# A change to a kernel

A Trainium2 kernel in raw Bass. Each change is traced through the code before it is run; then its result is given, and at the end why.

## The inputs

From the reference program:

~~~python
kernel_name = 'mk_flamingo_gated_d1_seqx_r8_ed53b6'
~~~

The reference program's inputs, by name, type and shape:

~~~text
x: float32 [32, 64, 256]
ctx_2048: float32 [32, 64, 256]
mask_BxS2_bk0: bool [32, 64]
g_xattn: float32 [1]
g_ffn: float32 [1]
L0_ffn_gate_w: float32 [16, 256]
L0_ffn_w1: float32 [16, 352, 256]
L0_ffn_w2: float32 [16, 256, 176]
L0_ffn_shared_w1: float32 [704, 256]
L0_ffn_shared_w2: float32 [256, 352]
~~~

## The kernel

This version passes the check below. Parts that the changes do not touch are left out, as marked.

~~~python
from contextlib import ExitStack
import concourse.bass as bass
from concourse import mybir
B, S, M, D = 32, 64, 64, 256
P = 128
N = B * S
T = N // P
BT = P // S
KC = D // P
G = 4
NGRP = T // G
GT = G * P
E, I, TOPK = 16, 176, 6
IC = 2
IR = I // IC
SI = 352
SC = -(-SI // P)
W1C = KC * 2 * I
ROW = D + E
U = 4
SLOT_TILES = (TOPK * N + E * (P - 1)) // P
ST = -(-SLOT_TILES // U) * U
EPS = 1e-5
MASKED = -1e30 * D ** 0.5
AHEAD = 3
C_IDENT, C_IOTA, C_TRI, C_K128, C_ID1, C_PAD, C_END = 0, 128, 256, 384, 400, 416, 417
HOT = 4
def srows(c):
    return min(P, SI - c * P)
def sparse_block(nc, x, ctx_n, ctx_t, mask, gates, gate_w, w1, w1s, w2, w2s, consts, sel, out):
    f32, f32r, f16 = mybir.dt.float32, mybir.dt.float32r, mybir.dt.float16
    u8, i32, u32 = mybir.dt.uint8, mybir.dt.int32, mybir.dt.uint32
    ALU, ACT, AX = mybir.AluOpType, mybir.ActivationFunctionType, mybir.AxisListType
    rows_dram = nc.dram_tensor("rows_dram", (N + P, ROW), f32, kind="Internal").ap()
    sums = [nc.dram_tensor(f"sum_{k}", (N + P, D), f32, kind="Internal").ap() for k in "xy"]
    with ExitStack() as stack:
        def sem(name):
            return stack.enter_context(nc.semaphore(name))
        def allocator(s):
            return lambda name, shape, dt=f32: s.enter_context(nc.sbuf_tensor(name, shape, dt))
# ... lines 41 to 44 left out
        rows = sb("rows", [P, G, ROW])
# ... lines 46 to 62 left out
        RAWC = max(W1C, SC * D)
# ... lines 64 to 74 left out
        x_in = sb("x_in", [P, 2, G, D])
# ... lines 76 to 83 left out
        act_s = sb("act_s", [P, 2, GT])
        hsh, hsl = sb("hsh", [P, SC, GT], f32r), sb("hsl", [P, SC, GT], f32r)
        zero = sb("zero", [P, ROW])
        first.close()
        HOT_BYTES = 2 * HOT * TOPK * (P + 2 * ST)
# ... lines 89 to 106 left out
        bank = stack.enter_context(nc.psum_tensor("bank", [P, 8, 512], f32))
        xnT_ps = bank[:, 0:2, :].rearrange("p b (t c n) -> p (b t) c n", t=2, c=KC)
        read_ps = bank[:, 0:2, :].rearrange("p b (t n) -> p (b t) n", t=2)
        score_ps = bank[:, 2, :].rearrange("p (t n) -> p t n", t=G)
        x2T_ps = bank[:, 3, :].rearrange("p (t c n) -> p t c n", t=2, c=KC)
        logit_ps = bank[:, 3, 0:G * E].rearrange("p (t e) -> p t e", t=G)
        outs_ps = bank[:, 3, :].rearrange("p (t n) -> p t n", t=2)
        gate_ps, up_ps = [bank[:, 4, :], bank[:, 6, :]], [bank[:, 5, :], bank[:, 7, :]]
# ... lines 115 to 119 left out
        consts_in, x_arrived, ctx_arrived = sem("consts_in"), sem("x_arrived"), sem("ctx_arrived")
        raw_in = [sem(f"raw_in_{k}") for k in range(4)]
        raw2_in = [sem(f"raw2_in_{k}") for k in range(2)]
        x2_stored, rows_stored, pads_stored = sem("x2_stored"), sem("rows_stored"), sem("pads_stored")
# ... lines 124 to 127 left out
        high_made, low_made = sem("high_made"), sem("low_made")
        gather_ids_made, scatter_ids_made = sem("gather_ids_made"), sem("scatter_ids_made")
        dma_allowed = sem("dma_allowed")
        high2_made, low2_made = sem("high2_made"), sem("low2_made")
        moments_made, rstd_made = sem("moments_made"), sem("rstd_made")
        xn_made, xnT_done, xnT_made = sem("xn_made"), sem("xnT_done"), sem("xnT_made")
        scored, max_made, exp_made = sem("scored"), sem("max_made"), sem("exp_made")
        probsT_done, probsT_made, readout_done = sem("probsT_done"), sem("probsT_made"), sem("readout_done")
        x2n_made = sem("x2n_made")
        x2T_done, xTh_made, xTl_made = sem("x2T_done"), sem("xTh_made"), sem("xTl_made")
        logits_done, logits_shifted, route_exp, weights_made = (
            sem("logits_done"), sem("logits_shifted"), sem("route_exp"), sem("weights_made"))
        s_up_done, s_tanh_made, s_act_made, s_high_made, s_low_made = (
            sem("s_up_done"), sem("s_tanh_made"), sem("s_act_made"), sem("s_high_made"), sem("s_low_made"))
# ... lines 142 to 158 left out
        identity = const[:, C_IDENT:C_IDENT + P]
        def wait(eng, s, value):
            if not (isinstance(value, int) and value <= 0):
                eng.wait_ge(s, value)
        def groups(eng, body):
            body(0)
            with eng.Fori(1, NGRP - 1) as n:
                body(n)
        def slot_tiles(eng, step, turn=None):
            turn = turn or (lambda i: None)
            for i in range(2):
                experts = turn(i)
                for k in range(U):
                    step(i * U + k, k, i, experts)
            with eng.Fori(2, ST // U - 1) as i:
                experts = turn(i)
                for k in range(U):
                    step(i * U + k, k, i, experts)
            experts = turn(ST // U - 1)
            for j in range(ST - U, ST + AHEAD):
                step(j, j % U, j // U, experts)
        turns_made = [0]
        def turn_experts(eng, i, before):
            first = i - before
            turns_made[0] += 1
            regs = [eng.alloc_register(f"expert_{turns_made[0]}_{q}") for q in range((1 + before) * U)]
            eng.load(regs, tile_expert[0:1, bass.ds(first * U, len(regs))])
            return {q - before * U: bass.RuntimeValue.of_register_unchecked(reg, min_val=0, max_val=E - 1)
                    for q, reg in enumerate(regs)}
        def high2(act, q):
            act.wait_ge(raw2_in[q % 2], 16 * (q // 2 + 1))
            nc.scalar.copy(W2h[:, 2 * q:2 * q + 2, :, :].rearrange("p e c n -> p (e c n)"),
                           raw2[:, q % 2, :, :].rearrange("p e n -> p (e n)")).then_inc(high2_made, 1)
        @block.sync
        def _(sp):
            def load_x(g):
                wait(sp, moments_made, 2 * g - 1)
                wait(sp, x2_stored, (g - 1) * 16)
                sp.dma_start(x_in[:, g % 2, :, :],
                             x[bass.ds(g * GT, GT), :].rearrange("(t p) d -> p t d", p=P)).then_inc(x_arrived, 16)
            def load_ctx(g):
                wait(sp, moments_made, 2 * g)
                sp.dma_start(ctxT_in[:, :, :, :], ctx_t[:, bass.ds(g * G, G), :, :]).then_inc(ctx_arrived, 16)
                sp.dma_start(ctx_in[:, :, :], ctx_n[bass.ds(g * GT, GT), :].rearrange("(t p) d -> p t d", p=P)
                             ).then_inc(ctx_arrived, 16)
            def load_piece(k, src, cols, made):
                wait(sp, low_made, made)
                sp.dma_start(raw[:, k, 0:cols], src).then_inc(raw_in[k], 16)
            def store_x2(g):
                sp.wait_ge(moments_made, 2 * g + 2)
                sp.dma_start(sums[0][bass.ds(g * GT, GT), :].rearrange("(t p) d -> p t d", p=P),
                             x_in[:, g % 2, :, :]).then_inc(x2_stored, 16)
            def store_rows(g):
                sp.wait_ge(weights_made, g + 1)
                sp.dma_start(rows_dram[bass.ds(g * GT, GT), :].rearrange("(t p) d -> p t d", p=P),
                             rows[:, :, :]).then_inc(rows_stored, 16)
            def store_shared(g, h):
                sp.wait_ge(s_out_made, 2 * g + h + 1)
                sp.dma_start(sums[1][bass.ds(g * GT + h * 2 * P, 2 * P), :].rearrange("(t p) d -> p t d", p=P),
                             y[:, 2 * h:2 * h + 2, :]).then_inc(shared_stored[h], 16)
            load_x(0)
            for dst, src in ((const[:, :], consts), (mask_words[:, :, :], mask), (selector[:, :], sel),
                             (gates_in[:, :], gates), (raw_gate[:, :, :], gate_w)):
                sp.dma_start(dst, src).then_inc(consts_in, 16)
            load_ctx(0)
            load_piece(0, w1s[:, 0, :], 2 * SI, 0)
            load_piece(1, w1s[:, 1, :], 2 * SI, 0)
            load_piece(2, w2s[:, :], SC * D, 0)
            load_x(1)
            for k in range(4):
                load_piece((3 + k) % 4, w1[k, :, :], W1C, k)
            sp.wait_ge(zero_made, 1)
# ... lines 231 to 233 left out
            store_x2(0)
            load_ctx(1)
            def body(n):
                store_rows(n)
                for k in range(4):
                    sp.wait_ge(low_made, n * 4 + 4 + k)
                    sp.dma_start(raw[:, (3 + k) % 4, 0:W1C], w1[n * 4 + 4 + k, :, :]).then_inc(raw_in[(3 + k) % 4], 16)
                    if k == 1 and n + 2 < NGRP:
                        load_x(n + 2)
                store_shared(n, 0)
                store_x2(n + 1)
                if n + 2 < NGRP:
                    load_ctx(n + 2)
                store_shared(n, 1)
            for n in range(NGRP - 1):
                body(n)
            store_rows(3)
            store_shared(3, 0)
            store_shared(3, 1)
            sp.wait_ge(s_down_done, 2 * NGRP)
            for q in range(E // 2):
                if q >= 2:
# ... lines 256 to 271 left out
            sp.dma_start(out[(NGRP - 1) * GT:, :].rearrange("(t p) d -> p t d", p=P),
                         part[:, (NGRP - 1) % 2, 0, :, :]).then_inc(out_stored, 16)
            sp.wait_ge(out_stored, 16 * NGRP)
        @block.tensor
        def _(pe):
            def split_product(dst, lh, ll, rh, rl, start, stop):
                nc.tensor.matmul(dst, lh, rh, start=start, stop=False)
                nc.tensor.matmul(dst, lh, rl, start=False, stop=False)
                return nc.tensor.matmul(dst, ll, rh, start=False, stop=stop)
            def transpose_xn(g):
                pe.wait_ge(xn_made, g + 1)
                for t in range(G):
                    for c in range(KC):
                        end = nc.tensor.transpose(xnT_ps[:, t, c, :], xn[:, t, c * P:(c + 1) * P], identity)
                end.then_inc(xnT_done, 1)
            def scores(g):
                pe.wait_ge(ctx_arrived, g * 32 + 32)
                pe.wait_ge(xnT_made, g + 1)
                for t in range(G):
                    nc.tensor.matmul(score_ps[:, t, :], selector_r[:, :],
                                     bias[:, bass.ds(g * G + t, 1), :].rearrange("b t m -> b (t m)"),
                                     start=True, stop=False)
                    for c in range(KC):
                        end = nc.tensor.matmul(score_ps[:, t, :], xnT[:, t, c, :], ctxT_in[:, t, c, :],
                                               start=False, stop=c == KC - 1)
                end.then_inc(scored, 1)
            def transpose_probs(g):
                pe.wait_ge(exp_made, g + 1)
                for t in range(G):
                    end = nc.tensor.transpose(score_ps[:, t, :], probs[:, t, :], identity)
                end.then_inc(probsT_done, 1)
            def readout(g):
                pe.wait_ge(probsT_made, g + 1)
                for t in range(G):
                    end = nc.tensor.matmul(read_ps[:, t, :], probsT[:, t, :], ctx_in[:, t, :], start=True, stop=True)
                end.then_inc(readout_done, 1)
            def transpose_x2n(g, h):
                if h == 0:
                    pe.wait_ge(x2n_made, g + 1)
                    wait(pe, s_out_made, 2 * g)
                else:
                    pe.wait_ge(xTl_made, 2 * g + 1)
                for t in range(2):
                    for c in range(KC):
                        end = nc.tensor.transpose(x2T_ps[:, t, c, :], rows[:, 2 * h + t, c * P:(c + 1) * P], identity)
                end.then_inc(x2T_done, 1)
            def logits(g):
                pe.wait_ge(xTl_made, 2 * g + 2)
                for t in range(G):
                    n = 0
                    for a in (xTh, xTl):
                        for b in (Gh, Gl):
                            for c in range(KC):
                                end = nc.tensor.matmul(logit_ps[:, t, :], a[:, c * GT + t * P:c * GT + (t + 1) * P],
                                                       b[:, c, :], start=n == 0, stop=n == 7)
                                n += 1
                end.then_inc(logits_done, 1)
            def shared_up(g, c):
                pe.wait_ge(xTl_made, 2 * g + 2)
                wait(pe, s_act_made, 3 * g + c - 1)
                r = srows(c)
                for dst, at in ((gate_ps[c % 2], 0), (up_ps[c % 2], SI)):
                    for k in range(KC):
                        a = slice(at + c * P, at + c * P + r)
                        tok = slice(k * GT, (k + 1) * GT)
                        end = split_product(dst[0:r, :], W1sh[:, k, a], W1sl[:, k, a], xTh[:, tok], xTl[:, tok],
                                            k == 0, k == KC - 1)
                end.then_inc(s_up_done, 1)
            def shared_down(g, h):
                pe.wait_ge(s_low_made, 3 * g + 3)
                if h == 0:
                    pe.wait_ge(route_exp, g + 1)
                else:
                    pe.wait_ge(s_out_made, 2 * g + 1)
                for t in range(2):
                    for c in range(SC):
                        r, tok = srows(c), slice((2 * h + t) * P, (2 * h + t + 1) * P)
                        end = split_product(outs_ps[:, t, :], hsh[0:r, c, tok], hsl[0:r, c, tok],
                                            W2sh[0:r, c, :], W2sl[0:r, c, :], c == 0, c == SC - 1)
                end.then_inc(s_down_done, 1)
            pe.wait_ge(consts_in, 16 * 5)
            pe.wait_ge(valid_reduced, 1)
            nc.tensor.matmul(valid_ps, selector[:, :], any_valid[:, :], start=True, stop=True).then_inc(valid_spread, 1)
            transpose_xn(0)
            pe.wait_ge(bias_made, 1)
            pe.wait_ge(gate_parts, 2)
            scores(0)
            transpose_probs(0)
            readout(0)
            pe.wait_ge(valid_made, 1)
            pe.wait_ge(low_made, 3)
            def body(n):
                transpose_x2n(n, 0)
                transpose_x2n(n, 1)
                shared_up(n, 0)
                logits(n)
                transpose_xn(n + 1)
                shared_up(n, 1)
                scores(n + 1)
                shared_up(n, 2)
                transpose_probs(n + 1)
                shared_down(n, 0)
                readout(n + 1)
                shared_down(n, 1)
            groups(pe, body)
            n = NGRP - 1
# ... lines 378 to 382 left out
            pe.wait_ge(routing_consts, 1)
            pe.wait_ge(weights_made, NGRP)
            nc.tensor.matmul(bank[:, 0, 0:(T + 1) * E], ones[:, :], zeros16[:, :], start=True, stop=False)
            nc.tensor.matmul(bank[:, 0, 0:T * E], tri[:, :], chosen[:, :, :].rearrange("p t e -> p (t e)"),
# ... lines 387 to 405 left out
                def transpose_rows(j1, k1, i1):
                    pe.wait_ge(gathered[k1], i1 * 16 + 16)
                    wait(pe, c_xTl_made, j1 - 1)
                    for c in range(KC):
                        end = nc.tensor.transpose(gT_ps[:, k1 % 2, c * P:(c + 1) * P],
                                                  rows[:, k1, c * P:(c + 1) * P], identity)
                    end.then_inc(c_xT_done, 1)
# ... lines 413 to 453 left out
        def _(act):
            def copy_xnT(g):
                act.wait_ge(xnT_done, g + 1)
                nc.scalar.copy(xnT[:, :, :, :].rearrange("p t c n -> p (t c n)"),
                               bank[:, 0:2, :].rearrange("p b n -> p (b n)")).then_inc(xnT_made, 1)
            def exp_scores(g):
                act.wait_ge(max_made, g + 1)
                for t in range(G):
                    end = nc.scalar.activation(probs[:, t, :], score_ps[:, t, :], ACT.Exp, bias=small[:, 1, t:t + 1],
                                               scale=D ** -0.5, accum_out=small[:, 2, t:t + 1])
                end.then_inc(exp_made, 1)
            def copy_probsT(g):
                act.wait_ge(probsT_done, g + 1)
                nc.scalar.copy(probsT[:, :, :].rearrange("p t n -> p (t n)"), bank[:, 2, :]).then_inc(probsT_made, 1)
            def high_x2n(g, h):
                act.wait_ge(x2T_done, 2 * g + h + 1)
                nc.scalar.copy(xTh[:, :].rearrange("p (c t n) -> p t c n", c=KC, t=G)[:, 2 * h:2 * h + 2, :, :],
                               x2T_ps).then_inc(xTh_made, 1)
            def exp_logits(g):
                act.wait_ge(logits_shifted, g + 1)
                nc.scalar.activation(router[:, 0, :, :], router[:, 1, :, :], ACT.Exp).then_inc(route_exp, 1)
            def shared_tanh(g, c):
                act.wait_ge(s_up_done, 3 * g + c + 1)
                wait(act, s_low_made, 3 * g + c - (1 if c else 0))
                r = srows(c)
                nc.scalar.activation(act_s[0:r, c % 2, :], gate_ps[c % 2][0:r, :], ACT.Tanh, scale=0.5
                                     ).then_inc(s_tanh_made, 1)
            def shared_high(g, c):
                act.wait_ge(s_act_made, 3 * g + c + 1)
                if c == 0:
                    wait(act, s_down_done, 2 * g)
                r = srows(c)
                nc.scalar.copy(hsh[0:r, c, :], act_s[0:r, c % 2, :]).then_inc(s_high_made, 1)
            def shared_out(g, h):
                act.wait_ge(s_down_done, 2 * g + h + 1)
                wait(act, shared_stored[h], g * 16)
                nc.scalar.copy(y[:, 2 * h:2 * h + 2, :], outs_ps).then_inc(s_out_made, 1)
            def high(k, dst, cols, value):
                act.wait_ge(raw_in[k], value)
                nc.scalar.copy(dst, raw[:, k, 0:cols]).then_inc(high_made, 1)
            def high_expert(e, k, value):
                high(k, W1h[:, bass.ds(e, 1), :, :].rearrange("p e c n -> p (e c n)"), W1C, value)
# ... lines 496 to 501 left out
            high(1, W1sh[:, 1, :], 2 * SI, 16)
            exp_scores(0)
            copy_probsT(0)
            high(2, W2sh[:, :, :].rearrange("p c n -> p (c n)"), SC * D, 16)
            for k in range(4):
                high_expert(k, (3 + k) % 4, 16 if k == 0 else 32)
            def body(n):
                def expert(k):
                    high_expert(n * 4 + 4 + k, (3 + k) % 4, n * 16 + (32 if k == 0 else 48))
                high_x2n(n, 0)
                high_x2n(n, 1)
                shared_tanh(n, 0)
                shared_high(n, 0)
                copy_xnT(n + 1)
                exp_logits(n)
                expert(0)
                shared_tanh(n, 1)
                shared_high(n, 1)
                exp_scores(n + 1)
                expert(1)
                shared_tanh(n, 2)
                shared_high(n, 2)
                copy_probsT(n + 1)
                expert(2)
                shared_out(n, 0)
                expert(3)
                shared_out(n, 1)
            groups(act, body)
            n = NGRP - 1
# ... lines 531 to 551 left out
            def step(j, k, i, experts):
                static = isinstance(j, int)
                def high_rows(j1, k1):
                    act.wait_ge(c_xT_done, j1 + 1)
                    nc.scalar.copy(xTh[:, (k1 % 2) * 2 * P:(k1 % 2 + 1) * 2 * P], gT_ps[:, k1 % 2, 0:2 * P]
                                   ).then_inc(c_xTh_made, 1)
# ... lines 558 to 569 left out
                if (not static) or 2 <= j <= ST + 1:
# ... lines 571 to 573 left out
                    nc.scalar.copy(y[:, k2, :], y_ps[:, k2 % 2, 0:D]).then_inc(c_y_made, 1)
            act.wait_ge(shared_stored[0], 16 * NGRP)
            act.wait_ge(shared_stored[1], 16 * NGRP)
            slot_tiles(act, step)
        @block.vector
        def _(dve):
            def chained(ins, value):
                ins.then_inc(vector_step, 1)
                dve.wait_ge(vector_step, value)
            def chain_over():
                dve.sem_clear(vector_step)
            def x_tile(g, t):
                return x_in[:, bass.ds(g % 2, 1), t, :].rearrange("p g d -> p (g d)")
            def moments_of(k, g):
                first = 2 if k else 1
                for t in range(G):
                    end = nc.vector.bn_stats(stats[:, k, t, :],
                                             x_tile(g, t))
                chained(end, first)
                for t in range(G):
                    end = nc.vector.bn_aggr(moments[:, k, t, :], stats[:, k, t, :])
                end.then_inc(moments_made, 1)
                chain_over()
            def norm(g, k, dst):
                dve.wait_ge(rstd_made, 2 * g + k + 1)
                for t in range(G):
                    end = nc.vector.tensor_scalar(dst[:, t, 0:D],
                                                  x_tile(g, t),
                                                  moments[:, k, t, 0:1], newton[:, k, 7, t:t + 1],
                                                  ALU.subtract, ALU.mult)
                return end
            def norm_x(g):
                norm(g, 0, xn).then_inc(xn_made, 1)
            def score_max(g):
                dve.wait_ge(scored, g + 1)
                chained(nc.vector.tensor_reduce(out=small[:, 0, :], in_=score_ps, axis=AX.X, op=ALU.max), 1)
                nc.vector.tensor_scalar(small[:, 1, :], small[:, 0, :], -(D ** -0.5), None, ALU.mult
                                        ).then_inc(max_made, 1)
                chain_over()
            def attend(g):
                dve.wait_ge(exp_made, g + 1)
                chained(nc.vector.reciprocal(small[:, 3, :], small[:, 2, :]), 1)
                chained(nc.vector.tensor_tensor(small[:, 4, :], small[:, 3, :], valid_gate[:, bass.ds(g * G, G)],
                                                ALU.mult), 2)
                chain_over()
                dve.wait_ge(readout_done, g + 1)
                for t in range(G):
                    xt = x_tile(g, t)
                    end = nc.vector.scalar_tensor_tensor(out=xt, in0=read_ps[:, t, :], scalar=small[:, 4, t:t + 1],
                                                         in1=xt, op0=ALU.mult, op1=ALU.add)
                chained(end, 1)
                moments_of(1, g)
            def norm_x2(g):
                wait(dve, rows_stored, g * 16)
                norm(g, 1, rows).then_inc(x2n_made, 1)
            def low_x2n(g, h):
                dve.wait_ge(xTh_made, 2 * g + h + 1)
                view = [a.rearrange("p (c t n) -> p t c n", c=KC, t=G)[:, 2 * h:2 * h + 2, :, :]
                        for a in (xTl[:, :], xTh[:, :].bitcast(f32))]
                for t in range(2):
                    end = nc.vector.tensor_tensor(view[0][:, t, :, :], x2T_ps[:, t, :, :], view[1][:, t, :, :],
                                                  ALU.subtract)
                end.then_inc(xTl_made, 1)
            def route(g):
                dve.wait_ge(logits_done, g + 1)
                chained(nc.vector.tensor_reduce(out=rsmall[:, 0, :], in_=logit_ps, axis=AX.X, op=ALU.max), 1)
                nc.vector.tensor_tensor(router[:, 1, :, :], logit_ps,
                                        rsmall[:, 0, :].unsqueeze(2).to_broadcast([P, G, E]), ALU.subtract
                                        ).then_inc(logits_shifted, 1)
                dve.wait_ge(route_exp, g + 1)
                chained(nc.vector.tensor_reduce(out=rsmall[:, 1, :], in_=router[:, 0, :, :], axis=AX.X, op=ALU.add), 2)
                chained(nc.vector.reciprocal(rsmall[:, 2, :], rsmall[:, 1, :]), 3)
                chained(nc.vector.tensor_tensor(router[:, 1, :, :], router[:, 0, :, :],
                                                rsmall[:, 2, :].unsqueeze(2).to_broadcast([P, G, E]), ALU.mult), 4)
                for t in range(G):
                    end = nc.vector.max(out=top8[:, t, :], in_=router[:, 1, t, :])
                chained(end, 5)
                chained(nc.vector.memset(top8[:, :, TOPK:8], -1.0), 6)
                for t in range(G):
                    end = nc.vector.match_replace(out=router[:, 2, t, :], in_to_replace=top8[:, t, :],
                                                  in_values=router[:, 1, t, :], imm_value=-1.0)
                chained(end, 7)
                now = chosen[:, bass.ds(g * G, G), :]
                chained(nc.vector.tensor_scalar(now, router[:, 2, :, :], 0.0, None, ALU.is_lt), 8)
                nc.vector.scalar_tensor_tensor(out=rows[:, :, D:ROW], in0=router[:, 1, :, :], scalar=half_tanh[:, :],
                                               in1=now, op0=ALU.mult, op1=ALU.mult).then_inc(weights_made, 1)
                chain_over()
            def shared_act(g, c):
                r = srows(c)
                a = act_s[0:r, c % 2, :]
                dve.wait_ge(s_tanh_made, 3 * g + c + 1)
                chained(nc.vector.scalar_tensor_tensor(out=a, in0=a, scalar=1.0, in1=gate_ps[c % 2][0:r, :],
                                                       op0=ALU.add, op1=ALU.mult), 1)
                nc.vector.scalar_tensor_tensor(out=a, in0=a, scalar=half_tanh[0:r, :], in1=up_ps[c % 2][0:r, :],
                                               op0=ALU.mult, op1=ALU.mult).then_inc(s_act_made, 1)
                chain_over()
            def one_hots(t):
                if t >= HOT:
                    dve.wait_ge(hot_used, t - HOT + 1)
                for of, number, width in ((hot_slot, slot_no, P), (hot_tile01, tile_no, ST)):
                    end = nc.vector.tensor_tensor(of[:, t % HOT, :, :],
                                                  iota[:, 0:width].unsqueeze(1).to_broadcast([P, TOPK, width]),
                                                  number[:, t, 0:TOPK].unsqueeze(2).to_broadcast([P, TOPK, width]),
                                                  ALU.is_equal)
                end.then_inc(hot_made, 1)
# ... lines 679 to 691 left out
            nc.vector.tensor_scalar(valid_gate[:, :], valid_ps, gate_tanh[:, 0:1], None, ALU.mult
                                    ).then_inc(valid_made, 1)
            norm_x(0)
            score_max(0)
            nc.vector.tensor_copy(iota[:, :], const[:, C_IOTA:C_IOTA + P])
            nc.vector.tensor_copy(tri[:, :], const[:, C_TRI:C_TRI + P])
            nc.vector.memset(ones[:, :], 1.0)
            nc.vector.memset(prefix[:, :, :], 0.0)
            nc.vector.memset(zeros16[:, :], 0.0).then_inc(routing_consts, 1)
            attend(0)
            norm_x2(0)
            def body(n):
                low_x2n(n, 0)
                dve.wait_ge(x_arrived, n * 16 + 32)
                low_x2n(n, 1)
                moments_of(0, n + 1)
                shared_act(n, 0)
                norm_x(n + 1)
                route(n)
                shared_act(n, 1)
                score_max(n + 1)
                shared_act(n, 2)
                attend(n + 1)
                norm_x2(n + 1)
            groups(dve, body)
            n = NGRP - 1
            low_x2n(n, 0)
            low_x2n(n, 1)
            shared_act(n, 0)
            route(n)
            shared_act(n, 1)
            dve.wait_ge(ranked, 1)
            over = wide[:, 0, :].rearrange("p (e k) -> p e k", e=E)
            chained(nc.vector.tensor_tensor(over, rank_ps[:, T, :].unsqueeze(2).to_broadcast([P, E, T]),
                                            const[:, C_K128:C_K128 + T].unsqueeze(1).to_broadcast([P, E, T]),
# ... lines 727 to 754 left out
                                  ).then_inc(places_made, 1)
            chain_over()
            shared_act(n, 2)
            dve.wait_ge(places_made, 1)
            for t in range(T):
                one_hots(t)
            dve.wait_ge(hot_used, T)
            chained(nc.vector.tensor_scalar(wide[:, 0, 0:ST], inverse_ps, 0.0, const[:, C_PAD:C_PAD + 1],
# ... lines 763 to 770 left out
                def low_rows(j1, k1):
                    dve.wait_ge(c_xTh_made, j1 + 1)
                    at = slice((k1 % 2) * 2 * P, (k1 % 2 + 1) * 2 * P)
                    nc.vector.tensor_tensor(xTl[:, at], gT_ps[:, k1 % 2, 0:2 * P], xTh[:, at].bitcast(f32),
                                            ALU.subtract).then_inc(c_xTl_made, 1)
                def ids(ring, j1, k1, made):
                    nc.vector.tensor_copy(ring[:, k1:k1 + 1], slot_ids[:, bass.ds(j1, 1)]).then_inc(made, 1)
# ... lines 778 to 811 left out
        def _(pool):
            def rstd(g, k):
                n = newton[:, k, :, :]
                step = [0]
                def chained(ins):
                    step[0] += 1
                    ins.then_inc(pool_step, 1)
                    pool.wait_ge(pool_step, step[0])
                pool.wait_ge(moments_made, 2 * g + k + 1)
                chained(nc.gpsimd.tensor_tensor(n[:, 0, :], moments[:, k, :, 1], eps[:, :], ALU.add))
                nc.gpsimd.tensor_scalar(n[:, 1, :], n[:, 0, :], -0.5, None, ALU.mult)
                chained(nc.gpsimd.tensor_scalar(n[:, 2, :].bitcast(i32), n[:, 0, :].bitcast(i32), -0.5,
                                                float(0x5f3759df), ALU.mult, ALU.add))
                for src, dst in ((2, 5), (5, 6), (6, 7)):
                    chained(nc.gpsimd.tensor_tensor(n[:, 3, :], n[:, src, :], n[:, src, :], ALU.mult))
                    chained(nc.gpsimd.tensor_tensor(n[:, 4, :], n[:, 3, :], n[:, 1, :], ALU.mult))
                    chained(nc.gpsimd.tensor_scalar(n[:, 3, :], n[:, 4, :], 1.5, None, ALU.add))
                    end = nc.gpsimd.tensor_tensor(n[:, dst, :], n[:, 3, :], n[:, src, :], ALU.mult)
                    if dst < 7:
                        chained(end)
                end.then_inc(rstd_made, 1)
                pool.sem_clear(pool_step)
            def low(dst, k, high, cols, value):
                pool.wait_ge(high_made, value)
                nc.gpsimd.tensor_tensor(dst, raw[:, k, 0:cols], high, ALU.subtract).then_inc(low_made, 1)
            def low_expert(e, k, value):
                low(W1l[:, bass.ds(e, 1), :, :].rearrange("p e c n -> p (e c n)"), k,
                    W1h[:, bass.ds(e, 1), :, :].bitcast(f32).rearrange("p e c n -> p (e c n)"), W1C, value)
            def shared_low(g, c):
                pool.wait_ge(s_high_made, 3 * g + c + 1)
                r = srows(c)
                nc.gpsimd.tensor_tensor(hsl[0:r, c, :], act_s[0:r, c % 2, :], hsh[0:r, c, :].bitcast(f32),
                                        ALU.subtract).then_inc(s_low_made, 1)
            nc.gpsimd.memset(eps[:, :], EPS).then_inc(pool_step, 1)
            pool.wait_ge(pool_step, 1)
            pool.sem_clear(pool_step)
            rstd(0, 0)
            for k in range(2):
                low(W1sl[:, k, :], k, W1sh[:, k, :].bitcast(f32), 2 * SI, k + 1)
            rstd(0, 1)
            low(W2sl[:, :, :].rearrange("p c n -> p (c n)"), 2, W2sh[:, :, :].bitcast(f32).rearrange("p c n -> p (c n)"),
                SC * D, 3)
            for k in range(4):
                low_expert(k, (3 + k) % 4, 4 + k)
            def body(n):
                def expert(k):
                    low_expert(n * 4 + 4 + k, (3 + k) % 4, n * 4 + 8 + k)
                rstd(n + 1, 0)
                shared_low(n, 0)
                expert(0)
                shared_low(n, 1)
                expert(1)
                shared_low(n, 2)
                expert(2)
                rstd(n + 1, 1)
                expert(3)
            groups(pool, body)
            for c in range(SC):
                shared_low(NGRP - 1, c)
            for q in range(E // 2):
                pool.wait_ge(high2_made, q + 1)
                at = slice(2 * q, 2 * q + 2)
                nc.gpsimd.tensor_tensor(W2l[:, at, :, :].rearrange("p e c n -> p (e c n)"),
                                        raw2[:, q % 2, :, :].rearrange("p e n -> p (e n)"),
                                        W2h[:, at, :, :].bitcast(f32).rearrange("p e c n -> p (e c n)"),
                                        ALU.subtract).then_inc(low2_made, 1)
            def no_wait_in_dma():
                pool.sem_inc(dma_allowed, 1)
            def gather(j, k):
                pool.wait_ge(gather_ids_made, j + 1)
                no_wait_in_dma()
                nc.gpsimd.indirect_dma_start(
                    out=rows[:, k, :], out_offset=None, in_=rows_dram,
                    in_offset=bass.IndirectOffsetOnAxis(ap=gather_ids[:, k:k + 1], axis=0),
                    bounds_check=N + P - 1).then_inc(gathered[k], 16)
# ... lines 887 to 911 left out
def kernel(x, ctx_2048, mask_BxS2_bk0, g_xattn, g_ffn, L0_ffn_gate_w, L0_ffn_w1, L0_ffn_w2,
# ... lines 913 to 943 left out
    args = {k: nc.dram_tensor("in_" + k, a.shape, mybir.dt.from_np(a.dtype), kind="ExternalInput").ap()
            for k, a in arrays.items()}
    out = nc.dram_tensor("out", (N, D), mybir.dt.float32, kind="ExternalOutput").ap()
# ... lines 947 to 950 left out
~~~

## The check

Each version is built for the chip and then run in the instruction-level simulator with its race detector on. The run must end, and the outputs must be finite and agree with the reference within bounds. A version can fail by a data race, a semaphore race, a deadlock, NaN or inf, wrong values, a read of memory that it has not written, or a refusal by the build. The simulator fills memory that was never written with NaN and refuses most reads of bytes that still belong to an earlier tile. The race detector takes semaphore waits and drains, with what follows from them, as order. Queue order serves between TensorE's matmuls and transposes, except in the row-tile case below; on another engine it does not order a compute instruction's write after an earlier compute instruction's read, whatever the distance. It also counts as data races, when nothing orders them, two engines on one PSUM bank and 32-partition quadrant, reads included; two matmuls from different row tiles of one tiling mode into one bank and quadrant; and two Pool instructions in which different Q7 cores both read or both write the same 16 partitions, the cores being counted from each operand's start partition. A wait on an engine's compute instruction covers its earlier compute instructions. Most reads of SBUF or PSUM bytes last written under another tensor's name are refused, padding included.

## Change 1, to the kernel above

~~~diff
--- before.py
+++ after.py
@@ -108,7 +108,7 @@
         xnT_ps = bank[:, 0:2, :].rearrange("p b (t c n) -> p (b t) c n", t=2, c=KC)
         read_ps = bank[:, 0:2, :].rearrange("p b (t n) -> p (b t) n", t=2)
         score_ps = bank[:, 2, :].rearrange("p (t n) -> p t n", t=G)
-        x2T_ps = bank[:, 3, :].rearrange("p (t c n) -> p t c n", t=2, c=KC)
+        x2T_ps = [bank[:, b, :].rearrange("p (t c n) -> p t c n", t=2, c=KC) for b in (3, 6)]
         logit_ps = bank[:, 3, 0:G * E].rearrange("p (t e) -> p t e", t=G)
         outs_ps = bank[:, 3, :].rearrange("p (t n) -> p t n", t=2)
         gate_ps, up_ps = [bank[:, 4, :], bank[:, 6, :]], [bank[:, 5, :], bank[:, 7, :]]
@@ -129,7 +129,8 @@
         gather_ids_made, scatter_ids_made = sem("gather_ids_made"), sem("scatter_ids_made")
         dma_allowed = sem("dma_allowed")
         high2_made, low2_made = sem("high2_made"), sem("low2_made")
-        moments_made, rstd_made = sem("moments_made"), sem("rstd_made")
+        moments_made = [sem("moments_made"), sem("moments2_made")]
+        rstd_made = [sem("rstd_made"), sem("rstd2_made")]
         xn_made, xnT_done, xnT_made = sem("xn_made"), sem("xnT_done"), sem("xnT_made")
         scored, max_made, exp_made = sem("scored"), sem("max_made"), sem("exp_made")
         probsT_done, probsT_made, readout_done = sem("probsT_done"), sem("probsT_made"), sem("readout_done")
@@ -162,8 +163,9 @@
                 eng.wait_ge(s, value)
         def groups(eng, body):
             body(0)
-            with eng.Fori(1, NGRP - 1) as n:
+            with eng.Fori(1, NGRP - 2) as n:
                 body(n)
+            body(NGRP - 2, front=False)
         def slot_tiles(eng, step, turn=None):
             turn = turn or (lambda i: None)
             for i in range(2):
@@ -192,12 +194,12 @@
         @block.sync
         def _(sp):
             def load_x(g):
-                wait(sp, moments_made, 2 * g - 1)
+                wait(sp, moments_made[0], g)
                 wait(sp, x2_stored, (g - 1) * 16)
                 sp.dma_start(x_in[:, g % 2, :, :],
                              x[bass.ds(g * GT, GT), :].rearrange("(t p) d -> p t d", p=P)).then_inc(x_arrived, 16)
             def load_ctx(g):
-                wait(sp, moments_made, 2 * g)
+                wait(sp, moments_made[1], g)
                 sp.dma_start(ctxT_in[:, :, :, :], ctx_t[:, bass.ds(g * G, G), :, :]).then_inc(ctx_arrived, 16)
                 sp.dma_start(ctx_in[:, :, :], ctx_n[bass.ds(g * GT, GT), :].rearrange("(t p) d -> p t d", p=P)
                              ).then_inc(ctx_arrived, 16)
@@ -205,7 +207,7 @@
                 wait(sp, low_made, made)
                 sp.dma_start(raw[:, k, 0:cols], src).then_inc(raw_in[k], 16)
             def store_x2(g):
-                sp.wait_ge(moments_made, 2 * g + 2)
+                sp.wait_ge(moments_made[1], g + 1)
                 sp.dma_start(sums[0][bass.ds(g * GT, GT), :].rearrange("(t p) d -> p t d", p=P),
                              x_in[:, g % 2, :, :]).then_inc(x2_stored, 16)
             def store_rows(g):
@@ -221,10 +223,10 @@
                              (gates_in[:, :], gates), (raw_gate[:, :, :], gate_w)):
                 sp.dma_start(dst, src).then_inc(consts_in, 16)
             load_ctx(0)
+            load_x(1)
             load_piece(0, w1s[:, 0, :], 2 * SI, 0)
             load_piece(1, w1s[:, 1, :], 2 * SI, 0)
             load_piece(2, w2s[:, :], SC * D, 0)
-            load_x(1)
             for k in range(4):
                 load_piece((3 + k) % 4, w1[k, :, :], W1C, k)
             sp.wait_ge(zero_made, 1)
@@ -234,16 +236,16 @@
             store_x2(0)
             load_ctx(1)
             def body(n):
+                if n + 2 < NGRP:
+                    load_x(n + 2)
                 store_rows(n)
                 for k in range(4):
                     sp.wait_ge(low_made, n * 4 + 4 + k)
                     sp.dma_start(raw[:, (3 + k) % 4, 0:W1C], w1[n * 4 + 4 + k, :, :]).then_inc(raw_in[(3 + k) % 4], 16)
-                    if k == 1 and n + 2 < NGRP:
-                        load_x(n + 2)
-                store_shared(n, 0)
                 store_x2(n + 1)
                 if n + 2 < NGRP:
                     load_ctx(n + 2)
+                store_shared(n, 0)
                 store_shared(n, 1)
             for n in range(NGRP - 1):
                 body(n)
@@ -280,6 +282,7 @@
                 return nc.tensor.matmul(dst, ll, rh, start=False, stop=stop)
             def transpose_xn(g):
                 pe.wait_ge(xn_made, g + 1)
+                wait(pe, moments_made[1], g)
                 for t in range(G):
                     for c in range(KC):
                         end = nc.tensor.transpose(xnT_ps[:, t, c, :], xn[:, t, c * P:(c + 1) * P], identity)
@@ -310,10 +313,10 @@
                     pe.wait_ge(x2n_made, g + 1)
                     wait(pe, s_out_made, 2 * g)
                 else:
-                    pe.wait_ge(xTl_made, 2 * g + 1)
+                    wait(pe, s_act_made, 3 * g - 1)
                 for t in range(2):
                     for c in range(KC):
-                        end = nc.tensor.transpose(x2T_ps[:, t, c, :], rows[:, 2 * h + t, c * P:(c + 1) * P], identity)
+                        end = nc.tensor.transpose(x2T_ps[h][:, t, c, :], rows[:, 2 * h + t, c * P:(c + 1) * P], identity)
                 end.then_inc(x2T_done, 1)
             def logits(g):
                 pe.wait_ge(xTl_made, 2 * g + 2)
@@ -326,17 +329,18 @@
                                                        b[:, c, :], start=n == 0, stop=n == 7)
                                 n += 1
                 end.then_inc(logits_done, 1)
-            def shared_up(g, c):
+            def shared_up(g, c, parts=(0, 1)):
                 pe.wait_ge(xTl_made, 2 * g + 2)
                 wait(pe, s_act_made, 3 * g + c - 1)
                 r = srows(c)
-                for dst, at in ((gate_ps[c % 2], 0), (up_ps[c % 2], SI)):
+                for dst, at in [((gate_ps[c % 2], 0), (up_ps[c % 2], SI))[q] for q in parts]:
                     for k in range(KC):
                         a = slice(at + c * P, at + c * P + r)
                         tok = slice(k * GT, (k + 1) * GT)
                         end = split_product(dst[0:r, :], W1sh[:, k, a], W1sl[:, k, a], xTh[:, tok], xTl[:, tok],
                                             k == 0, k == KC - 1)
-                end.then_inc(s_up_done, 1)
+                if 1 in parts:
+                    end.then_inc(s_up_done, 1)
             def shared_down(g, h):
                 pe.wait_ge(s_low_made, 3 * g + 3)
                 if h == 0:
@@ -358,20 +362,23 @@
             scores(0)
             transpose_probs(0)
             readout(0)
+            transpose_xn(1)
             pe.wait_ge(valid_made, 1)
             pe.wait_ge(low_made, 3)
-            def body(n):
+            def body(n, front=True):
                 transpose_x2n(n, 0)
                 transpose_x2n(n, 1)
                 shared_up(n, 0)
                 logits(n)
-                transpose_xn(n + 1)
+                scores(n + 1)
                 shared_up(n, 1)
-                scores(n + 1)
-                shared_up(n, 2)
                 transpose_probs(n + 1)
+                shared_up(n, 2, (0,))
+                readout(n + 1)
+                shared_up(n, 2, (1,))
+                if front:
+                    transpose_xn(n + 2)
                 shared_down(n, 0)
-                readout(n + 1)
                 shared_down(n, 1)
             groups(pe, body)
             n = NGRP - 1
@@ -468,7 +475,7 @@
             def high_x2n(g, h):
                 act.wait_ge(x2T_done, 2 * g + h + 1)
                 nc.scalar.copy(xTh[:, :].rearrange("p (c t n) -> p t c n", c=KC, t=G)[:, 2 * h:2 * h + 2, :, :],
-                               x2T_ps).then_inc(xTh_made, 1)
+                               x2T_ps[h]).then_inc(xTh_made, 1)
             def exp_logits(g):
                 act.wait_ge(logits_shifted, g + 1)
                 nc.scalar.activation(router[:, 0, :, :], router[:, 1, :, :], ACT.Exp).then_inc(route_exp, 1)
@@ -502,29 +509,31 @@
             high(1, W1sh[:, 1, :], 2 * SI, 16)
             exp_scores(0)
             copy_probsT(0)
+            copy_xnT(1)
             high(2, W2sh[:, :, :].rearrange("p c n -> p (c n)"), SC * D, 16)
             for k in range(4):
                 high_expert(k, (3 + k) % 4, 16 if k == 0 else 32)
-            def body(n):
+            def body(n, front=True):
                 def expert(k):
                     high_expert(n * 4 + 4 + k, (3 + k) % 4, n * 16 + (32 if k == 0 else 48))
                 high_x2n(n, 0)
                 high_x2n(n, 1)
+                expert(0)
                 shared_tanh(n, 0)
                 shared_high(n, 0)
-                copy_xnT(n + 1)
                 exp_logits(n)
-                expert(0)
+                exp_scores(n + 1)
                 shared_tanh(n, 1)
                 shared_high(n, 1)
-                exp_scores(n + 1)
+                copy_probsT(n + 1)
                 expert(1)
+                expert(2)
                 shared_tanh(n, 2)
                 shared_high(n, 2)
-                copy_probsT(n + 1)
-                expert(2)
+                if front:
+                    copy_xnT(n + 2)
+                expert(3)
                 shared_out(n, 0)
-                expert(3)
                 shared_out(n, 1)
             groups(act, body)
             n = NGRP - 1
@@ -582,6 +591,11 @@
                 dve.wait_ge(vector_step, value)
             def chain_over():
                 dve.sem_clear(vector_step)
+            def shared_low(g, c):
+                dve.wait_ge(s_high_made, 3 * g + c + 1)
+                r = srows(c)
+                nc.vector.tensor_tensor(hsl[0:r, c, :], act_s[0:r, c % 2, :], hsh[0:r, c, :].bitcast(f32),
+                                        ALU.subtract).then_inc(s_low_made, 1)
             def x_tile(g, t):
                 return x_in[:, bass.ds(g % 2, 1), t, :].rearrange("p g d -> p (g d)")
             def moments_of(k, g):
@@ -592,10 +606,10 @@
                 chained(end, first)
                 for t in range(G):
                     end = nc.vector.bn_aggr(moments[:, k, t, :], stats[:, k, t, :])
-                end.then_inc(moments_made, 1)
+                end.then_inc(moments_made[k], 1)
                 chain_over()
             def norm(g, k, dst):
-                dve.wait_ge(rstd_made, 2 * g + k + 1)
+                dve.wait_ge(rstd_made[k], g + 1)
                 for t in range(G):
                     end = nc.vector.tensor_scalar(dst[:, t, 0:D],
                                                   x_tile(g, t),
@@ -631,7 +645,7 @@
                 view = [a.rearrange("p (c t n) -> p t c n", c=KC, t=G)[:, 2 * h:2 * h + 2, :, :]
                         for a in (xTl[:, :], xTh[:, :].bitcast(f32))]
                 for t in range(2):
-                    end = nc.vector.tensor_tensor(view[0][:, t, :, :], x2T_ps[:, t, :, :], view[1][:, t, :, :],
+                    end = nc.vector.tensor_tensor(view[0][:, t, :, :], x2T_ps[h][:, t, :, :], view[1][:, t, :, :],
                                                   ALU.subtract)
                 end.then_inc(xTl_made, 1)
             def route(g):
@@ -692,26 +706,35 @@
             nc.vector.tensor_scalar(valid_gate[:, :], valid_ps, gate_tanh[:, 0:1], None, ALU.mult
                                     ).then_inc(valid_made, 1)
             norm_x(0)
+            dve.wait_ge(x_arrived, 32)
+            moments_of(0, 1)
             score_max(0)
             nc.vector.tensor_copy(iota[:, :], const[:, C_IOTA:C_IOTA + P])
             nc.vector.tensor_copy(tri[:, :], const[:, C_TRI:C_TRI + P])
             nc.vector.memset(ones[:, :], 1.0)
             nc.vector.memset(prefix[:, :, :], 0.0)
             nc.vector.memset(zeros16[:, :], 0.0).then_inc(routing_consts, 1)
+            norm_x(1)
             attend(0)
             norm_x2(0)
-            def body(n):
+            def body(n, front=True):
                 low_x2n(n, 0)
-                dve.wait_ge(x_arrived, n * 16 + 32)
+                if front:
+                    dve.wait_ge(x_arrived, n * 16 + 48)
                 low_x2n(n, 1)
-                moments_of(0, n + 1)
+                if front:
+                    moments_of(0, n + 2)
                 shared_act(n, 0)
-                norm_x(n + 1)
                 route(n)
+                score_max(n + 1)
+                shared_low(n, 0)
                 shared_act(n, 1)
-                score_max(n + 1)
+                if front:
+                    norm_x(n + 2)
+                shared_low(n, 1)
+                attend(n + 1)
                 shared_act(n, 2)
-                attend(n + 1)
+                shared_low(n, 2)
                 norm_x2(n + 1)
             groups(dve, body)
             n = NGRP - 1
@@ -719,7 +742,9 @@
             low_x2n(n, 1)
             shared_act(n, 0)
             route(n)
+            shared_low(n, 0)
             shared_act(n, 1)
+            shared_low(n, 1)
             dve.wait_ge(ranked, 1)
             over = wide[:, 0, :].rearrange("p (e k) -> p e k", e=E)
             chained(nc.vector.tensor_tensor(over, rank_ps[:, T, :].unsqueeze(2).to_broadcast([P, E, T]),
@@ -755,6 +780,7 @@
                                   ).then_inc(places_made, 1)
             chain_over()
             shared_act(n, 2)
+            shared_low(n, 2)
             dve.wait_ge(places_made, 1)
             for t in range(T):
                 one_hots(t)
@@ -817,7 +843,7 @@
                     step[0] += 1
                     ins.then_inc(pool_step, 1)
                     pool.wait_ge(pool_step, step[0])
-                pool.wait_ge(moments_made, 2 * g + k + 1)
+                pool.wait_ge(moments_made[k], g + 1)
                 chained(nc.gpsimd.tensor_tensor(n[:, 0, :], moments[:, k, :, 1], eps[:, :], ALU.add))
                 nc.gpsimd.tensor_scalar(n[:, 1, :], n[:, 0, :], -0.5, None, ALU.mult)
                 chained(nc.gpsimd.tensor_scalar(n[:, 2, :].bitcast(i32), n[:, 0, :].bitcast(i32), -0.5,
@@ -829,7 +855,7 @@
                     end = nc.gpsimd.tensor_tensor(n[:, dst, :], n[:, 3, :], n[:, src, :], ALU.mult)
                     if dst < 7:
                         chained(end)
-                end.then_inc(rstd_made, 1)
+                end.then_inc(rstd_made[k], 1)
                 pool.sem_clear(pool_step)
             def low(dst, k, high, cols, value):
                 pool.wait_ge(high_made, value)
@@ -837,37 +863,29 @@
             def low_expert(e, k, value):
                 low(W1l[:, bass.ds(e, 1), :, :].rearrange("p e c n -> p (e c n)"), k,
                     W1h[:, bass.ds(e, 1), :, :].bitcast(f32).rearrange("p e c n -> p (e c n)"), W1C, value)
-            def shared_low(g, c):
-                pool.wait_ge(s_high_made, 3 * g + c + 1)
-                r = srows(c)
-                nc.gpsimd.tensor_tensor(hsl[0:r, c, :], act_s[0:r, c % 2, :], hsh[0:r, c, :].bitcast(f32),
-                                        ALU.subtract).then_inc(s_low_made, 1)
             nc.gpsimd.memset(eps[:, :], EPS).then_inc(pool_step, 1)
             pool.wait_ge(pool_step, 1)
             pool.sem_clear(pool_step)
             rstd(0, 0)
             for k in range(2):
                 low(W1sl[:, k, :], k, W1sh[:, k, :].bitcast(f32), 2 * SI, k + 1)
+            rstd(1, 0)
             rstd(0, 1)
             low(W2sl[:, :, :].rearrange("p c n -> p (c n)"), 2, W2sh[:, :, :].bitcast(f32).rearrange("p c n -> p (c n)"),
                 SC * D, 3)
             for k in range(4):
                 low_expert(k, (3 + k) % 4, 4 + k)
-            def body(n):
+            def body(n, front=True):
                 def expert(k):
                     low_expert(n * 4 + 4 + k, (3 + k) % 4, n * 4 + 8 + k)
-                rstd(n + 1, 0)
-                shared_low(n, 0)
+                if front:
+                    rstd(n + 2, 0)
                 expert(0)
-                shared_low(n, 1)
                 expert(1)
-                shared_low(n, 2)
                 expert(2)
                 rstd(n + 1, 1)
                 expert(3)
             groups(pool, body)
-            for c in range(SC):
-                shared_low(NGRP - 1, c)
             for q in range(E // 2):
                 pool.wait_ge(high2_made, q + 1)
                 at = slice(2 * q, 2 * q + 2)
~~~

### Trace

1. Hunks in order.
   - `x2T_ps` becomes a list over banks 3 and 6.
   - `moments_made` and `rstd_made` each split into two semaphores.
   - `groups` becomes body(0), Fori(1, 2), body(2, front=False).
   - SP: `load_x` and `load_ctx` thresholds change; `load_x(1)` moves earlier; `load_x(n + 2)` goes to the head of the body; `store_shared(n, 0)` goes later.
   - PE: `transpose_xn` gets a wait; `transpose_x2n` half 1 waits on `s_act_made`; `shared_up` takes parts; `transpose_xn` runs one group further ahead.
   - ACT: `expert(0)` moves ahead of `shared_tanh(n, 0)` and `exp_logits(n)`; `copy_xnT` runs ahead.
   - DVE: gains `shared_low`; `moments_of(0, ·)` and `norm_x` run one group further ahead.
   - Pool: loses `shared_low`; `rstd(·, 0)` runs ahead.

2. Loop counts. NGRP is 4, so the bodies run for n = 0, 1, 2. With front they reach group n+2 = 2 and 3, and body(2) skips it. SP uses `range(NGRP - 1)` with `n + 2 < NGRP`, which gives load_x(2) and load_x(3). The counts agree on all engines.

3. Banks 3 and 6. Half 1 of x2T now writes bank 6, which is gate_ps[1], last read by shared_act(g-1, 1). The wait `s_act_made, 3 * g - 1` covers that: for g = 1 it is 2, meaning chunks 0 and 1 of group 0 are done. shared_up(n, 1) rewrites bank 6 behind `xTl_made, 2 * g + 2`, by which time both halves were read by DVE, whose subtraction follows ACT's copy through `xTh_made`. The bank moves are covered.

4. The early transpose_xn(1). It writes banks 0 and 1, which readout(0) filled. The new `wait(pe, moments_made[1], g)` is 1 for g = 1, and moments_of(1, 0) comes after attend(0)'s chained reads of read_ps. DVE's rewrite of xn in norm_x(1) follows score_max(0), which waited for `scored`, a PE instruction later than transpose_xn(0). Both directions are ordered.

5. shared_low on DVE. It reads SBUF act_s and hsh and writes hsl, all SBUF and legal for the engine. It waits `s_high_made, 3 * g + c + 1`. hsl's old readers are PE's shared_down(g-1, ·); s_high_made for c = 0 follows ACT's wait `s_down_done, 2 * g`. For c = 1 and 2 ACT's queue is past that wait. Closed.

6. x_in and load_x. load_x(g) overwrites x_in[:, g % 2], which held group g-2. Who reads that half last? `norm_x2` calls `norm(g, 1, rows)`, whose operand is `x_tile(g, t)`, so the last DVE reader is norm_x2(g-2), after attend and moments_of(1, g-2).
   - Before, load_x(2) waited moments_made ≥ 3, the third increment being moments_of(0, 1), issued on DVE in body(0) after norm_x2(0). That covered the read.
   - Now load_x(2) waits `moments_made[0]` ≥ 2 and `x2_stored` ≥ 16. The second increment of moments_made[0] is moments_of(0, 1), which now stands in the DVE prologue before score_max(0), norm_x(1), attend(0) and norm_x2(0). It covers none of them.

7. Does another SP wait cover norm_x2(0)?
   - x2_stored 16 comes from store_x2(0), behind `moments_made[1]` ≥ 1, which is moments_of(1, 0). norm_x2(0) is later on DVE.
   - load_ctx(1) uses the same threshold of 1.
   - The pieces wait low_made up to 3. The third low on Pool follows rstd(0, 1), which only releases norm_x2(0); the high it waits on follows copy_xnT(1), which follows transpose_xn(1) and so moments_of(1, 0) again.
   - `zero_made`'s increment and SP lines 231 to 233 are left out. No printed DVE line between attend(0) and body(0) raises zero_made.
   - rows_stored and weights_made appear only after load_x(2), since it now heads the SP body.

   So DVE's four tensor_scalar reads of x_in[:, 0] in norm_x2(0) and the DMA write of x_in[:, 0] by load_x(2) have no chain between them. In likely timing the reads finish first, but the detector counts waits, not time.

8. The same for g = 3. load_x(3) waits moments_made[0] ≥ 3, which is moments_of(0, 2) in DVE body(0), ahead of norm_x2(1) at the end of that body. x2_stored 32 rests on moments_of(1, 1), also ahead. SP's earlier store_shared(0, 1) leads through s_out_made 2 to shared_low(0, 2), again ahead of norm_x2(1). The second trip would be unordered too.

9. ACT's moved expert(0). In body(0) it waits raw_in[3] ≥ 32. raw_in[3] has 16 from the load of w1[0]; the next 16 come from SP's body(0) load of w1[4], which stands after `store_rows(0)`. store_rows(0) waits weights_made ≥ 1, the last instruction of DVE's route(0), which waits `route_exp` ≥ 1. That is raised by exp_logits(0), which ACT issues after expert(0). ACT waits for SP, SP for DVE, DVE for ACT: a closed cycle at n = 0 on every schedule.

10. Order of the two. load_x(2) precedes store_rows(0) on SP and depends on nothing inside the cycle. norm_x2(0) is in the DVE prologue and needs only rstd(0, 1), reached before ACT's body(0) stops. So both racing accesses execute before the engines come to rest.

11. Remaining places. rstd(1, 0) on Pool waits moments_made[0] ≥ 2, given in the prologue. DVE's prologue wait x_arrived ≥ 32 is met by load_x(1), which needs only moments_made[0] ≥ 1. shared_up's split keeps one s_up_done increment per chunk. Nothing further turns up.

12. Forecast. Two faults stand. The unordered overwrite of x_in[:, 0] by load_x(2) against norm_x2(0) needs no particular schedule for a detector that follows waits, and its accesses run first. The ACT–SP–DVE cycle at expert(0) would stop the kernel shortly after, so a deadlock report is the alternative if races are only listed once a run ends. A data race on x_in is expected as the first failure.

Verdict before the run: it fails with a data race (chance of passing: 2 in 100).

### Result

The version failed with a data race.

~~~text
RaceCondition: Single-core race (core 0)
WRITE(x_in) without proper synchronization with prior op READ(x_in) which is DVE instruction #52, but this WRITE is only synchronized with DVE instructions through #51. The current op is SDMA packets on HWDGE queue of SP (qSPDynamicHW) engines 0,1,2,3,4,5,6,7,8,9,10,11,12,13,14,15 (#22 on engine 0).
Prior Instruction I-2415 : DVE TensorScalarPtr wait:S[rstd2_made]>=1 out=[dt.float32@rows_set:[[1088, 128], [1, 256]]] in=[dt.float32@x_in_set:[[2048, 128], [1, 256]], dt.float32@moments_set+8:[[16, 128], [1, 1]], dt.float32@newton_set+60:[[64, 128], [1, 1]]] op0=AluOpType.subtract reverse0=False op1=AluOpType.mult reverse1=False apply_transpose=False is_tensor_scalar_addr=False is_scalar_tensor_tensor=False is_tensor_tensor_scan=False negate_second_output=False 
Current Instruction I-83 :  SP DMACopy wait:S[x2_stored]>=16 out=[dt.float32@x_in_set:[[2048, 128], [256, 4], [1, 256]]] in=[dt.float32@in_x_set+262144:[[256, 128], [32768, 4], [1, 256]]] queue=qSPDynamicHW mode=Copy oob_is_err=True cce_op=AluOpType.bypass single_packet=False ant_dge_precooked=True  update:S[x_arrived]+=16
~~~

## Trying a fix

Step 6 found it: the DMA waiting x2_stored>=16 is load_x(2), and DVE #52 is a read of norm_x2(0), which nothing through #51 covers. Step 8's load_x(3) needs the same x2n_made wait. Step 9's deadlock behind it needs expert(0) put after exp_logits(n).

~~~diff
--- before.py
+++ after.py
@@ -196,4 +196,5 @@
             def load_x(g):
                 wait(sp, moments_made[0], g)
+                wait(sp, x2n_made, g - 1)
                 wait(sp, x2_stored, (g - 1) * 16)
                 sp.dma_start(x_in[:, g % 2, :, :],
@@ -519,8 +520,8 @@
                 high_x2n(n, 0)
                 high_x2n(n, 1)
-                expert(0)
                 shared_tanh(n, 0)
                 shared_high(n, 0)
                 exp_logits(n)
+                expert(0)
                 exp_scores(n + 1)
                 shared_tanh(n, 1)
~~~

x2n_made reaches g - 1 with the last instruction of norm_x2(g - 2), which covers every earlier DVE read of that half. For load_x(3) it comes at the end of DVE body(0), which needs only work SP has already issued. With exp_logits(n) ahead of expert(0), route(n), store_rows(n) and the weight load can proceed. No new space or count arises. The left-out tails, where shared_low moved to DVE, remain the chief risk. Chance of passing: 83 in 100.

The patched version failed with a data race.

~~~text
RaceCondition: Single-core race (core 0)
WRITE(hot_tile01) without proper synchronization with prior op READ(raw) which is Pool instruction #145, but this WRITE is only synchronized with Pool instructions through #144.
Prior Instruction I-3530 :  PL TensorTensor wait:S[high_made]>=19 out=[dt.float32r@W1l_set+10560:[[11264, 128], [1, 704]]] in=[dt.float32@raw_set+1536:[[3072, 128], [1, 704]], dt.float32@W1h_set+10560:[[11264, 128], [1, 704]]] op=AluOpType.subtract  update:S[low_made]++1
Current Instruction I-2830 : DVE TensorTensor out=[dt.float16@hot_tile01_set:[[2688, 128], [1, 672]]] in=[dt.float16@iota_set:[[128, 128], [0, 6], [1, 112]], dt.float16@tile_no_set:[[128, 128], [1, 6], [0, 112]]] op=AluOpType.is_equal  update:S[hot_made]++1
~~~

### A second try, on top of the first

The first try's fault is gone, and neither a race on x_in nor the deadlock is reported; another fault now shows. Pool #145, waiting high_made>=19, is the last low_expert, which reads raw and raises low_made to 3 + 16 = 19. DVE then writes hot_tile01 in one_hots, likely on raw's bytes. Before the change, ACT's tanh for chunk (3, 2) waited s_low_made>=10, raised by Pool's shared_low(3, 0), queued after that read; DVE followed through s_tanh_made. The change moved shared_low to DVE, so s_low_made no longer says anything of Pool's last reads. SP's wait on s_down_done before the second weights lost the same cover. A wait for low_made>=19 ahead of DVE's shared_low(3, 0) restores both, while one at one_hots would come too late for SP's wait on s_down_done.

~~~diff
--- before.py
+++ after.py
@@ -744,4 +744,5 @@
             shared_act(n, 0)
             route(n)
+            dve.wait_ge(low_made, 3 + E)
             shared_low(n, 0)
             shared_act(n, 1)
~~~

The count is exact: three shared pieces and sixteen experts. Pool's last low needs only ACT's expert(3) in body(2), which depends on nothing in the DVE tail, so no cycle forms. The wait stands where Pool's queue order used to put shared_low(3, 0), so every chain through s_low_made or s_tanh_made covers raw again. Reuse of other freed buffers in left-out tail lines stays a risk. Chance of passing: 85 in 100.

The patched version passed the check.

The pass confirms the x_in, `expert(0)` and `low_made` waits and moves together; none was run alone or on a chip. It cures the faults, giving up `expert(0)`'s early place. The order in the tails, SP's exposure included, rests on left-out lines. "every chain through s_low_made or s_tanh_made" is too wide: only counts from 10 and 12. "needs only ACT's expert(3)" omits `rstd(3, 1)`, queued ahead on Pool.

## Why change 1 failed

The deciding rule is the check's: a write needs a chain of waits, or of waits and drains, from the last reader of its bytes on another engine. In the passing kernel `wait(sp, moments_made, 2 * g - 1)` demanded 3, and that increment was `moments_of(0, 1)` in DVE's body(0), queued behind `norm_x2(0)`. Hoisting it took that protection away.

The fault on `raw` obeys the same rule across engines: a wait on an engine's compute instruction covers the earlier compute instructions of that engine and what that engine had itself waited for by then. A semaphore whose producer moves from Pool to DVE no longer vouches for Pool's queue beyond what DVE has waited for, so the patch has DVE wait for `low_made` before it raises `s_low_made` to 10.

On a chip the hazard is real, since the Trainium skill's architecture page calls unsynchronised engine access to one memory a hazard. SP gets there only after a Pool `low` behind `rstd(0, 1)`, though, so the reads likely finish first. Harm was not run.

The trace in hindsight. Step 11's "Nothing further turns up" is false, and with it step 12's count of two faults. The run after the first try showed a third: with `shared_low` moved to DVE, `s_low_made` no longer shows that Pool's last `low` is done, and `rstd(3, 1)` stands ahead of that `low`. The patched version waits for `low_made` at `3 + E` ahead of DVE's tail `shared_low(n, 0)`.

Step 6 decided the first fault. Step 7 tested the remaining SP waits; it noted left-out lines around `zero_made`, and the first message settles them, since SP was synchronised with DVE only through #51.

Step 8's same race for `load_x(3)` recounts correctly (thresholds 3 and 32, `s_out_made` 2) but was not run by itself; the added wait closes it at 2.

Step 9's cycle holds in the code: `raw_in[3]` has 16, ACT wants 32, and the second load stands behind `store_rows(0)`. It was not run to a hang. The patched version lacks it, because `exp_logits(n)` now precedes `expert(0)`.

To carry over. When a producer step is hoisted a group ahead or moved to another engine, recheck each wait that used its count as evidence that some other instruction, queued ahead of it before the move, had finished: here the DMA refill of a double buffer leaned on a moments count for `norm_x2`, and reuse of `raw` leaned on `s_low_made` for Pool's last `low`.
